# A change to a kernel

A Trainium2 kernel in raw Bass. Each change is traced through the code before it is run; then its result is given, and at the end why.

## The inputs

From the reference program:

~~~python
kernel_name = 'mk_adj_preln_d1_adj_r2_5d5061'
_drawn_inputs = setup_inputs
def setup_inputs(seed: int=0):
    np.random.seed(seed)
    _w = jnp.asarray
    def _rec_inputs():
        import jax
        import jax.numpy as jnp
        _gk = jax.random.key(seed)
        x = -0.0005207 + 1.001 * jax.random.normal(jax.random.fold_in(_gk, 1), (8, 1024, 128), jnp.float32)
        _a = jax.random.bernoulli(jax.random.fold_in(_gk, 2), 0.00195312, (8, 1024, 1024))
        _a = jnp.logical_or(_a, jnp.swapaxes(_a, -1, -2))
        _a = jnp.logical_or(_a, jnp.eye(1024, dtype=bool))
        adj = _a.astype(jnp.int32)
        return (x, adj)
    x, adj = _rec_inputs()
    def _L0_gnn_setup():
        import jax, jax.numpy as jnp
        import numpy as np
        B, N, IN_F, OUT_F, H, NUM_EDGE_TYPES = (16, 256, 128, 128, 8, 50)
        HEAD_DIM = OUT_F // H
        LN_EPS = 1e-05
        key = jax.random.key(seed)
        ks = jax.random.split(key, 8)
        x = jax.random.normal(ks[0], (B, N, IN_F), dtype=jnp.float32)
        adj = jax.random.randint(ks[1], (B, N, N), 0, 2, dtype=jnp.int32)
        edge_types = jax.random.randint(ks[2], (B, N, N), 0, NUM_EDGE_TYPES, dtype=jnp.int32)
        W = jax.random.normal(ks[3], (IN_F, OUT_F), dtype=jnp.float32) / np.sqrt(IN_F)
        a1 = jax.random.normal(ks[4], (HEAD_DIM,), dtype=jnp.float32) / np.sqrt(HEAD_DIM)
        a2 = jax.random.normal(ks[5], (HEAD_DIM,), dtype=jnp.float32) / np.sqrt(HEAD_DIM)
        edge_emb = jax.random.normal(ks[6], (NUM_EDGE_TYPES, H), dtype=jnp.float32) * 0.02
        edge_emb = edge_emb.at[0].set(0.0)
        ln_gamma = jnp.ones((OUT_F,), dtype=jnp.float32)
        ln_beta = jnp.zeros((OUT_F,), dtype=jnp.float32)
        return {'x': x, 'adj': adj, 'edge_types': edge_types, 'W': W, 'a1': a1, 'a2': a2, 'edge_emb': edge_emb, 'ln_gamma': ln_gamma, 'ln_beta': ln_beta}
    _L0_gnn_all = _L0_gnn_setup()
    _L0_gnn_in = {k: v for k, v in _L0_gnn_all.items() if k in ('W', 'a1', 'a2', 'edge_emb', 'ln_gamma', 'ln_beta')}
    del _L0_gnn_all
    return {'x': x, 'adj': adj, 'L0_gnn_W': _L0_gnn_in['W'], 'L0_gnn_a1': _L0_gnn_in['a1'], 'L0_gnn_a2': _L0_gnn_in['a2'], 'L0_gnn_edge_emb': _L0_gnn_in['edge_emb'], 'L0_gnn_ln_gamma': _L0_gnn_in['ln_gamma'], 'L0_gnn_ln_beta': _L0_gnn_in['ln_beta']}
def setup_inputs(seed=0):
    import zlib
    import numpy as np
    out = dict(_drawn_inputs(seed))
    spreads = {'L0_gnn_ln_gamma': (1.0, 0.2), 'L0_gnn_ln_beta': (0.0, 0.1)}
    factors = {'L0_gnn_edge_emb': 32.15}
    for name, (base, spread) in spreads.items():
        noise = np.random.default_rng([zlib.crc32(name.encode()), seed]).standard_normal(out[name].shape)
        drawn = base * np.exp(spread * noise) if base else spread * noise
        out[name] = jnp.asarray(drawn.astype(out[name].dtype))
    for name, factor in factors.items():
        out[name] = (out[name] * factor).astype(out[name].dtype)
    return out
~~~

## The kernel

This version passes the check below. Lines that stand in the diff are not repeated here, as marked.

~~~python
import numpy as np
import concourse.bass as bass
from concourse import mybir
from contextlib import ExitStack
F32 = mybir.dt.float32
BF16 = mybir.dt.bfloat16
FP8 = mybir.dt.float8e4
U32 = mybir.dt.uint32
U8 = mybir.dt.uint8
ALU = mybir.AluOpType
ACT = mybir.ActivationFunctionType
AX = mybir.AxisListType
def gat_block(nc, x, adj, W, a1, a2, edge_emb, gamma, beta, out):
    Bn, N, F = x.shape
    H = edge_emb.shape[1]
    DH = F // H
    P = 128
    T = N // P
    R = 4
    K = T // R
    V = DH + 1
    C = 2 * V
    PARTS = 3
    CP = PARTS * C
    PITCH = 128
    BANK = 512
    NG = 4
    SLOPE = 0.2
    EPS = 1e-5
    BIG = float(2 ** 60)
    RHO_CAP = 100.0
    DVE_UNITS = [2, 1, 1, 1, 1, 1, 1, 2]
    DVE_G = sum(DVE_UNITS)
    ACT_G = H * T - DVE_G
    s1_rows = nc.dram_tensor("s1_rows", (2, H, N), F32, kind="Internal").ap()
    ctx = ExitStack()
    with ctx:
        def sb(name, shape, dt):
            return ctx.enter_context(nc.sbuf_tensor(name, shape, dt))
        def pb(name, shape, dt):
            return ctx.enter_context(nc.psum_tensor(name, shape, dt))
# ... lines 42 to 48 stand in the diff
        w_s = sb("w_s", [P, 2 * H], F32)
        edge = sb("edge", [P, H], F32)
        gam = sb("gam", [P, F], F32)
        bet = sb("bet", [P, F], F32)
        x_ln = sb("x_ln", [P, T, F], F32)
# ... lines 54 to 67 stand in the diff
        sT = sb("sT", [H, N], F32)
        smax = sb("smax", [2 * H, 1], F32)
        smax_diag = sb("smax_diag", [2 * H, H], F32)
        m_bc = sb("m_bc", [P, H], F32)
        expo = sb("expo", [P, 3, T, H], F32)
# ... lines 73 to 80 stand in the diff
        sumg = [sb(f"sumg{p}", [P, T, H, C], F32) for p in range(2)]
        summ = [sb(f"summ{p}", [P, T, H * V], F32) for p in range(2)]
        lone = sb("lone", [P, T], F32)
        num = sb("num", [P, T * H, V], F32)
        rden = sb("rden", [P, T * H], F32)
# ... lines 86 to 100 stand in the diff
        x_res_ld = sem("x_res_ld")
        adj_ld = sem("adj_ld")
        s1_st = sem("s1_st")
        s1bc_ld = [sem(f"s1bc_ld{q}") for q in range(H // 2)]
        out_st = sem("out_st")
        ident_zero = sem("ident_zero")
        consts = sem("consts")
        waits_met = sem("waits_met")
        ws_prod = sem("ws_prod")
# ... lines 110 to 118 stand in the diff
        hrep_done = sem("hrep_done")
        s_ps = sem("s_ps")
        sT_ps = sem("sT_ps")
        s_kept = sem("s_kept")
        thr_done = sem("thr_done")
        wsum_done = sem("wsum_done")
        sT_done = sem("sT_done")
        smax_done = sem("smax_done")
        diag_done = sem("diag_done")
        m_ps = sem("m_ps")
        m_done = sem("m_done")
# ... lines 130 to 139 stand in the diff
        gen_act = sem("gen_act")
        gen_dve = sem("gen_dve")
        g_done = sem("g_done")
        acc_done = sem("acc_done")
        sumg_done = sem("sumg_done")
        mterm_ps = sem("mterm_ps")
        summ_done = sem("summ_done")
        p_sub = sem("p_sub")
        p_lone = sem("p_lone")
        p_rho = sem("p_rho")
        p_add = sem("p_add")
        p_fix = sem("p_fix")
        p_rden = sem("p_rden")
# ... lines 153 to 162 stand in the diff
        p_y = sem("p_y")
        p_out = sem("p_out")
        def nodes(ap2d):
            return ap2d.rearrange("(k p r) f -> p k r f", k=K, p=P)
        def tiles(t):
            return t.rearrange("p (k r) f -> p k r f", k=K)
        def graph(ap, b):
            return ap[b, :, :] if isinstance(b, int) else ap[bass.ds(b, 1), :, :].rearrange("a n f -> (a n) f")
# ... lines 171 to 176 stand in the diff
                batch(i * 2 + 1, 1, True, True)
                batch(i * 2 + 2, 0, True, True)
            batch(Bn - 1, 1, False, True)
        @block.sync
        def _(sp):
            sp.dma_start(x_ln[:, :, :].rearrange("p (k r) f -> p k r f", k=K), nodes(x[0, :, :])).then_inc(x_ln_ld, 16)
            sp.dma_start(w_sb[:, :], W).then_inc(const_ld, 16)
            for c, v in enumerate((a1, a2)):
                sp.dma_start(a12[:, c, :], v.rearrange("(a d) -> a d", a=1).broadcast_to([P, DH])).then_inc(const_ld, 16)
            sp.dma_start(edge[:, :], edge_emb[1:2, :].broadcast_to([P, H])).then_inc(const_ld, 16)
            for t_, v in ((gam, gamma), (bet, beta)):
                sp.dma_start(t_[:, :], v.rearrange("(a d) -> a d", a=1).broadcast_to([P, F])).then_inc(const_ld, 16)
            def scores_out(n, p):
                sp.wait_ge(sT_done, n + 1)
# ... lines 191 to 197 stand in the diff
                        settle(sp)
                    sp.dma_start(s1bc[:, 2 * q:2 * q + 2, :],
                                 s1_rows[p:p + 1, 2 * q:2 * q + 2, :].broadcast_to([P, 2, N])).then_inc(s1bc_ld[q], 16)
            def load_x_ln(n):
                sp.wait_ge(ln_done, n)
# ... lines 203 to 212 stand in the diff
                if front:
                    load_x_ln(b + 1)
                if post:
                    store_out(b - 1)
                load_x_res(b)
                if front:
                    scores_out(b + 1, 1 - p)
            each_batch(sp, batch)
            store_out(Bn - 1)
            sp.wait_ge(out_st, Bn * 16)
        @block.gpsimd
# ... lines 224 to 229 stand in the diff
            for w in wsum:
# ... lines 231 to 279 stand in the diff
                last.then_inc(wh_ps, 1)
# ... lines 281 to 314 stand in the diff
                    head(b, p, h)
# ... lines 316 to 329 stand in the diff
            def gen(b, p, h):
# ... lines 331 to 347 stand in the diff
            def h_rep(n):
                act.wait_ge(hT_done, n + 1)
# ... lines 350 to 421 stand in the diff
                dve.wait_ge(s1bc_ld[h // 2], (b + 1) * 16)
                if not (first and h < NG):
                    dve.wait_ge(acc_done, n - NG + 1)
                settle(dve)
                for j in range(DVE_UNITS[h]):
                    v.tensor_scalar(g8[:, h % NG, j // R, :, j % R], s1bc[:, h, :], thr[p][:, j, h:h + 1], None,
                                    ALU.is_gt, saturate=False).then_inc(gen_dve, 1)
            def mask_g(b, p, h):
                dve.wait_ge(gen_act, b * ACT_G + sum(T - u for u in DVE_UNITS[:h + 1]))
                dve.wait_ge(gen_dve, b * DVE_G + sum(DVE_UNITS[:h + 1]))
                v.tensor_tensor(g[:, h % NG, :, :], g[:, h % NG, :, :], mask[p][:, :, :], ALU.bitwise_and).then_inc(g_done, 1)
            def sum_parts(b, p, h):
                dve.wait_ge(acc_done, b * H + h + 1)
                v.tensor_reduce(sumg[p][:, :, h, :], acc[h % 2][:, :, 0:CP].rearrange("p t (a c) -> p t c a", a=PARTS),
                                axis=AX.X, op=ALU.add).then_inc(sumg_done, 1)
            def sum_mterm(b, p, q):
                dve.wait_ge(mterm_ps, b * (T // 2) + q + 1)
                v.tensor_reduce(summ[p][:, 2 * q:2 * q + 2, :],
                                mps[:, :, 0:PARTS * H * V].rearrange("p t (a c) -> p t c a", a=PARTS),
# ... lines 441 to 447 stand in the diff
                for t in range(T):
                    v.bn_stats(stats[:, t, :], x_ln[:, t, :]).then_inc(ln_stats, 1)
                dve.wait_ge(ln_stats, (n + 1) * T)
# ... lines 451 to 477 stand in the diff
                dve.wait_ge(smax_done, n + 1)
# ... lines 479 to 513 stand in the diff
                sg = sumg[p][:, :, :, :].rearrange("p t h c -> p (t h) c")
                sm = summ[p][:, :, :].rearrange("p t (h c) -> p (t h) c", c=V)
                r = rho[p][:, :, :].rearrange("p t (h a) -> p (t h) a", a=1).broadcast_to([P, T * H, V])
                v.tensor_scalar(lone[:, :], summ[p][:, :, DH], 0.0, None, ALU.is_equal).then_inc(p_lone, 1)
                v.tensor_tensor(num[:, :, :], sg[:, :, 0:V], r, ALU.mult).then_inc(p_rho, 1)
                dve.wait_ge(p_lone, n + 1)
                v.tensor_tensor(sm, sm, sg[:, :, V:C], ALU.subtract).then_inc(p_sub, 1)
                dve.wait_ge(p_rho, n + 1)
                dve.wait_ge(p_sub, n + 1)
                v.tensor_tensor(num[:, :, :], num[:, :, :], sm, ALU.add).then_inc(p_add, 1)
                dve.wait_ge(p_add, n + 1)
                nt = num[:, :, :].rearrange("p (t h) c -> p t (h c)", t=T)
                for t in range(T):
                    v.scalar_tensor_tensor(nt[:, t, :], wsum[p][:, :, :].rearrange("p h c -> p (h c)"), lone[:, t:t + 1],
                                           nt[:, t, :], ALU.mult, ALU.add).then_inc(p_fix, 1)
                dve.wait_ge(p_fix, (n + 1) * T)
                v.reciprocal(rden[:, :], num[:, :, DH]).then_inc(p_rden, 1)
                dve.wait_ge(p_rden, n + 1)
                v.tensor_tensor(agg[:, :, :].rearrange("p t (h c) -> p (t h) c", c=DH), num[:, :, 0:DH],
                                rden[:, :].rearrange("p (q a) -> p q a", a=1).broadcast_to([P, T * H, DH]),
                                ALU.mult).then_inc(p_agg, 1)
            def out_stats(n):
                dve.wait_ge(p_agg, n + 1)
                for t in range(T):
                    v.bn_stats(stats2[:, t, :], agg[:, t, :]).then_inc(p_stats, 1)
                dve.wait_ge(p_stats, (n + 1) * T)
# ... lines 540 to 568 stand in the diff
                                w_sb[:, :].rearrange("p (h d) -> p h d", h=H),
                                a12[:, c:c + 1, :].broadcast_to([P, H, DH]), ALU.mult).then_inc(ws_prod, 1)
            dve.wait_ge(ws_prod, 2)
            v.tensor_reduce(w_s[:, :], wa_prod[:, :, :].rearrange("p c (h d) -> p (c h) d", h=H), axis=AX.X,
                            op=ALU.add).then_inc(ws_done, 1)
# ... lines 574 to 591 stand in the diff
                    if h:
# ... lines 593 to 600 stand in the diff
                            out_stats(b - 1)
                        if h == 1:
                            out_norm(b - 1)
# ... lines 604 to 622 stand in the diff
            combine(Bn - 1, 1)
            out_stats(Bn - 1)
            out_norm(Bn - 1)
            out_elu(Bn - 1)
_INS = ['x', 'adj', 'L0_gnn_W', 'L0_gnn_a1', 'L0_gnn_a2', 'L0_gnn_edge_emb', 'L0_gnn_ln_gamma', 'L0_gnn_ln_beta']
def kernel(**inputs):
    import concourse.bacc as _bacc
    from concourse.bass_utils import run_bass_kernel_spmd as _run
    nc = _bacc.Bacc("TRN2", target_bir_lowering=False, num_devices=1)
    arrays, args = {}, []
    for name in _INS:
        a = np.ascontiguousarray(inputs[name])
        arrays[f"in_{name}_dram"] = a
        args.append(nc.dram_tensor(f"in_{name}_dram", a.shape, mybir.dt.from_np(a.dtype), kind="ExternalInput").ap())
    o = nc.dram_tensor("out_0_dram", inputs['x'].shape, F32, kind="ExternalOutput").ap()
    gat_block(nc, *args, o)
    r = _run(nc, [arrays], core_ids=[0])
    return r.results[0]["out_0_dram"]
~~~

## The check

Each version is built for the chip and then run in the instruction-level simulator with its race detector on. The run must end, and the outputs must be finite and agree with the reference within bounds. A version can fail by a data race, a semaphore race, a deadlock, NaN or inf, wrong values, a read of memory that it has not written, or a refusal by the build. The simulator fills memory that was never written with NaN and refuses most reads of bytes that still belong to an earlier tile.

## Change 1, to the kernel above

~~~diff
--- before.py
+++ after.py
@@ -42,7 +42,8 @@
         def sem(name):
             return ctx.enter_context(nc.semaphore(name))
         ident = sb("ident", [P, P], F32)
-        ones = sb("ones", [16, P], F32)
+        ones = sb("ones", [2 * H, P], F32)
+        minus_half = sb("minus_half", [P, T], F32)
         w_sb = sb("w_sb", [P, F], F32)
         a12 = sb("a12", [P, 2, DH], F32)
         wa_prod = sb("wa_prod", [P, 2, F], F32)
@@ -54,14 +55,13 @@
         x_res = sb("x_res", [P, T, F], F32)
         stats = sb("stats", [P, T, 6], F32)
         mv = sb("mv", [P, T, 2], F32)
+        var = sb("var", [P, T], F32)
         rs = sb("rs", [P, T], F32)
-        rs_t = sb("rs_t", [P, T], F32)
         xn = sb("xn", [P, T, F], F32)
         hT = sb("hT", [P, N], F32)
         hsum = sb("hsum", [P, 1], F32)
         hsum_rep = sb("hsum_rep", [P, P], F32)
-        s1n = sb("s1n", [P, T, H], F32)
-        s2n = sb("s2n", [P, T, H], F32)
+        sn = sb("sn", [P, T, 2 * H], F32)
         thr = [sb(f"thr{p}", [P, T, H], F32) for p in range(2)]
         bigs2 = [sb(f"bigs2{p}", [P, T, H], F32) for p in range(2)]
         wsum = [sb(f"wsum{p}", [P, H, V], F32) for p in range(2)]
@@ -73,8 +73,7 @@
         bd = sb("bd", [P, 2, T, H], F32)
         rho = [sb(f"rho{p}", [P, T, H], F32) for p in range(2)]
         s1bc = sb("s1bc", [P, H, N], F32)
-        xf = sb("xf", [P, T * H, C], F32)
-        xp = [sb(f"xp{p}", [P, T, H, PARTS, C], BF16) for p in range(2)]
+        xp = [sb(f"xp{p}", [P, T, H, PARTS, C], F32) for p in range(2)]
         adj8 = sb("adj8", [P, T, N], U8)
         mask = [sb(f"mask{p}", [P, K, N], U32) for p in range(2)]
         g = sb("g", [P, NG, K, N], U32)
@@ -86,15 +85,17 @@
         agg = sb("agg", [P, T, F], F32)
         stats2 = sb("stats2", [P, T, 6], F32)
         mv2 = sb("mv2", [P, T, 2], F32)
+        var2 = sb("var2", [P, T], F32)
         rs2 = sb("rs2", [P, T], F32)
-        rs2_t = sb("rs2_t", [P, T], F32)
         e_out = sb("e_out", [P, T, F], F32)
-        y = sb("y", [P, T, F], F32)
         acc = [pb(f"acc{q}", [P, T, PITCH], F32) for q in range(2)]
         mps = pb("mps", [P, 2, BANK], F32)
         fps = pb("fps", [P, 2 * BANK], F32)
+        mps_flat = mps[:, :, :].rearrange("p a c -> p (a c)")
         g8 = g[:, :, :, :].bitcast(FP8).rearrange("p n k (i r) -> p n k i r", r=R)
         mask8 = [m[:, :, :].bitcast(FP8).rearrange("p k (i r) -> p k i r", r=R) for m in mask]
+        xp16 = [q[:, :, :, :, :].bitcast(BF16).rearrange("p t h a (c w) -> p t h a c w", w=2)[:, :, :, :, :, 1]
+                for q in xp]
         adj_w = adj8[:, :, :].bitcast(F32)
         const_ld = sem("const_ld")
         x_ln_ld = sem("x_ln_ld")
@@ -110,9 +111,8 @@
         ws_done = sem("ws_done")
         ln_stats = sem("ln_stats")
         ln_mv = sem("ln_mv")
-        ln_ln = sem("ln_ln")
-        ln_rs0 = sem("ln_rs0")
-        ln_newton = sem("ln_newton")
+        ln_var = sem("ln_var")
+        ln_rs = sem("ln_rs")
         ln_done = sem("ln_done")
         hT_ps = sem("hT_ps")
         hT_done = sem("hT_done")
@@ -130,10 +130,8 @@
         expo_step = sem("expo_step")
         exp_done = sem("exp_done")
         wh_ps = sem("wh_ps")
-        xf_done = sem("xf_done")
-        hi_done = sem("hi_done")
+        values_done = sem("values_done")
         rest1 = sem("rest1")
-        mid_done = sem("mid_done")
         xp_done = sem("xp_done")
         mask_ps = sem("mask_ps")
         mask_done = sem("mask_done")
@@ -153,10 +151,8 @@
         p_agg = sem("p_agg")
         p_stats = sem("p_stats")
         p_mv = sem("p_mv")
-        p_ln = sem("p_ln")
-        p_rs0 = sem("p_rs0")
-        p_newton = sem("p_newton")
-        p_norm = sem("p_norm")
+        p_var = sem("p_var")
+        p_rs = sem("p_rs")
         p_gam = sem("p_gam")
         p_z = sem("p_z")
         p_exp = sem("p_exp")
@@ -171,6 +167,8 @@
         block = ctx.enter_context(nc.Block())
         def settle(eng):
             eng.sem_inc(waits_met, 1)
+        def is_zero(n):
+            return isinstance(n, int) and n == 0
         def each_batch(eng, batch):
             batch(0, 0, True, False)
             with eng.Fori(0, Bn // 2 - 1) as i:
@@ -191,7 +189,7 @@
                 sp.dma_start(s1_rows[p, :, :], sT[:, :]).then_inc(s1_st, 16)
                 sp.wait_ge(s1_st, (n + 1) * 16)
                 for q in range(H // 2):
-                    if not (isinstance(n, int) and n == 0):
+                    if not is_zero(n):
                         sp.wait_ge(gen_act, (n - 1) * ACT_G + ACT_G - sum(T - u for u in DVE_UNITS[2 * q + 2:]))
                         settle(sp)
                         sp.wait_ge(gen_dve, (n - 1) * DVE_G + sum(DVE_UNITS[:2 * q + 2]))
@@ -203,10 +201,10 @@
                 sp.dma_start(tiles(x_ln[:, :, :]), nodes(graph(x, n))).then_inc(x_ln_ld, 16)
             def store_out(n):
                 sp.wait_ge(p_out, n + 1)
-                sp.dma_start(nodes(graph(out, n)), tiles(y[:, :, :])).then_inc(out_st, 16)
+                sp.dma_start(nodes(graph(out, n)), tiles(x_res[:, :, :])).then_inc(out_st, 16)
             def load_x_res(n):
-                if not (isinstance(n, int) and n == 0):
-                    sp.wait_ge(p_y, n)
+                if not is_zero(n):
+                    sp.wait_ge(out_st, n * 16)
                 sp.dma_start(tiles(x_res[:, :, :]), nodes(graph(x, n))).then_inc(x_res_ld, 16)
             scores_out(0, 0)
             def batch(b, p, front, post):
@@ -224,6 +222,7 @@
         def _(pool):
             pool.memset(ident[:, :], 0.0).then_inc(ident_zero, 1)
             pool.memset(ones[:, :], 1.0).then_inc(consts, 1)
+            pool.memset(minus_half[:, :], -0.5).then_inc(consts, 1)
             pool.wait_ge(ident_zero, 1)
             pool.affine_select(out=ident[:, :], in_=ident[:, :], compare_op=ALU.not_equal, fill=1.0, base=0,
                                pattern=[[-1, P]], channel_multiplier=1).then_inc(consts, 1)
@@ -231,49 +230,62 @@
                 pool.memset(w[:, :, DH:V], float(N)).then_inc(consts, 1)
             def load_adj(n):
                 pool.dma_start(tiles(adj8[:, :, :]), nodes(graph(adj, n))).then_inc(adj_ld, 16)
+            def inverse_roots(n, var_done, var_, rs_, done):
+                pool.wait_ge(var_done, n + 1)
+                pool.tensor_tensor(rs_[:, :], var_[:, :], minus_half[:, :], ALU.pow).then_inc(done, 1)
             load_adj(0)
-            pool.wait_ge(mask_ps, K)
-            load_adj(1)
-            with pool.Fori(2, Bn) as n:
-                pool.wait_ge(mask_ps, n * K)
-                load_adj(n)
+            pool.wait_ge(consts, 5)
+            inverse_roots(0, ln_var, var, rs, ln_rs)
+            def batch(b, p, front, post):
+                if front:
+                    pool.wait_ge(mask_ps, (b + 1) * K)
+                    load_adj(b + 1)
+                if post:
+                    inverse_roots(b - 1, p_var, var2, rs2, p_rs)
+                if front:
+                    inverse_roots(b + 1, ln_var, var, rs, ln_rs)
+            each_batch(pool, batch)
+            inverse_roots(Bn - 1, p_var, var2, rs2, p_rs)
         @block.tensor
         def _(pe):
-            pe.wait_ge(consts, 4)
+            pe.wait_ge(consts, 5)
             def mask_transpose(n, k):
-                if k == 0:
+                if k:
+                    pe.wait_ge(mask_done, n * K + k)
+                else:
                     pe.wait_ge(adj_ld, (n + 1) * 16)
-                    if not (isinstance(n, int) and n == 0):
-                        pe.wait_ge(xf_done, n)
-                else:
-                    pe.wait_ge(mask_done, n * K + k)
-                for t in range(T):
-                    last = nc.tensor.transpose(fps[:, t * P:(t + 1) * P], adj_w[:, t, k * P:(k + 1) * P], ident[:, :])
+                    if not is_zero(n):
+                        pe.wait_ge(summ_done, n * (T // 2))
+                for t in range(T):
+                    last = nc.tensor.transpose(mps_flat[:, t * P:(t + 1) * P], adj_w[:, t, k * P:(k + 1) * P], ident[:, :])
                 last.then_inc(mask_ps, 1)
             def h_transpose(n):
                 pe.wait_ge(ln_done, n + 1)
-                pe.wait_ge(mask_done, (n + 1) * K)
+                if not is_zero(n):
+                    pe.wait_ge(values_done, n * 4)
                 for t in range(T):
                     last = nc.tensor.transpose(fps[:, t * P:(t + 1) * P], xn[:, t, :], ident[:, :])
                 last.then_inc(hT_ps, 1)
             def scores(n):
                 pe.wait_ge(hT_done, n + 1)
-                if isinstance(n, int) and n == 0:
-                    pe.wait_ge(ws_done, 1)
-                else:
-                    pe.wait_ge(summ_done, n * (T // 2))
-                for t in range(T):
-                    nc.tensor.matmul(mps[:, 0, t * 2 * H:(t + 1) * 2 * H], hT[:, t * P:(t + 1) * P], w_s[:, :],
+                if is_zero(n):
+                    pe.wait_ge(ws_done, 2)
+                for t in range(T):
+                    nc.tensor.matmul(fps[:, t * 2 * H:(t + 1) * 2 * H], hT[:, t * P:(t + 1) * P], w_s[:, :],
                                      start=True, stop=True)
                 pe.wait_ge(hrep_done, n + 1)
-                nc.tensor.matmul(mps[:, 0, P:2 * P], hsum_rep[:, :], w_sb[:, :], start=True, stop=True).then_inc(s_ps, 1)
-                for c in range(2):
-                    last = nc.tensor.matmul(fps[0:2 * H, c * BANK:(c + 1) * BANK], w_s[:, :],
-                                            hT[:, c * BANK:(c + 1) * BANK], start=True, stop=True)
+                nc.tensor.matmul(fps[:, P:2 * P], hsum_rep[:, :], w_sb[:, :], start=True, stop=True).then_inc(s_ps, 1)
+            def scores_by_row(n):
+                pe.wait_ge(s_kept, (n + 1) * 2)
+                pe.wait_ge(wsum_done, n + 1)
+                for t in range(T):
+                    last = nc.tensor.transpose(fps[0:2 * H, t * P:(t + 1) * P], sn[:, t, :], ident[:, :])
                 last.then_inc(sT_ps, 1)
-            def max_and_values(n):
+            def largest(n):
                 pe.wait_ge(diag_done, n + 1)
-                nc.tensor.matmul(mps[:, 1, 0:H], ones[:, :], smax_diag[:, :], start=True, stop=True).then_inc(m_ps, 1)
+                nc.tensor.matmul(fps[:, 0:H], ones[:, :], smax_diag[:, :], start=True, stop=True).then_inc(m_ps, 1)
+            def node_values(n):
+                pe.wait_ge(m_done, n + 1)
                 for t in range(T):
                     last = nc.tensor.matmul(fps[:, t * F:(t + 1) * F], hT[:, t * P:(t + 1) * P], w_sb[:, :],
                                             start=True, stop=True)
@@ -281,34 +293,37 @@
             def head(b, p, h):
                 n = b * H + h
                 pe.wait_ge(g_done, n + 1)
-                if h >= 2 or not (isinstance(b, int) and b == 0):
+                if h >= 2 or not is_zero(b):
                     pe.wait_ge(sumg_done, n - 1)
                 settle(pe)
                 for t in range(T):
                     for j in range(T):
-                        last = nc.tensor.matmul(acc[h % 2][:, t, 0:CP], g8[:, h % NG, j // R, t * P:(t + 1) * P, j % R],
-                                                xp[p][:, j, h, :, :].rearrange("p a c -> p (a c)"),
+                        last = nc.tensor.matmul(acc[h % 2][:, t, 0:CP].rearrange("p (a c) -> p a c", a=PARTS),
+                                                g8[:, h % NG, j // R, t * P:(t + 1) * P, j % R],
+                                                xp16[p][:, j, h, :, :],
                                                 start=(j == 0), stop=(j == T - 1))
                 last.then_inc(acc_done, 1)
             def mterm(b, p, q):
                 if q:
                     pe.wait_ge(summ_done, b * (T // 2) + q)
                 else:
-                    pe.wait_ge(m_done, b + 1)
+                    pe.wait_ge(mask_done, (b + 1) * K)
                 settle(pe)
                 for c in range(2):
                     t = 2 * q + c
                     for j in range(T):
                         last = nc.tensor.matmul(mps[:, c, 0:PARTS * H * V],
                                                 mask8[p][:, j // R, t * P:(t + 1) * P, j % R],
-                                                xp[p][:, j, :, :, V:C].rearrange("p h a c -> p a h c"),
+                                                xp16[p][:, j, :, :, V:C].rearrange("p h a c -> p a h c"),
                                                 start=(j == 0), stop=(j == T - 1))
                 last.then_inc(mterm_ps, 1)
+            h_transpose(0)
+            scores(0)
+            scores_by_row(0)
+            largest(0)
+            node_values(0)
             for k in range(K):
                 mask_transpose(0, k)
-            h_transpose(0)
-            scores(0)
-            max_and_values(0)
             def batch(b, p, front, post):
                 pe.wait_ge(xp_done, b + 1)
                 for h in range(H):
@@ -316,14 +331,18 @@
                     if h < T // 2:
                         mterm(b, p, h)
                     if front:
-                        if h < K:
-                            mask_transpose(b + 1, h)
+                        if h == 1:
+                            h_transpose(b + 1)
+                        elif h == 2:
+                            scores(b + 1)
                         elif h == 3:
-                            h_transpose(b + 1)
+                            scores_by_row(b + 1)
                         elif h == 4:
-                            scores(b + 1)
+                            largest(b + 1)
+                            mask_transpose(b + 1, 0)
                         elif h == 5:
-                            max_and_values(b + 1)
+                            node_values(b + 1)
+                            mask_transpose(b + 1, 1)
             each_batch(pe, batch)
         @block.scalar
         def _(act):
@@ -331,17 +350,14 @@
                 n = b * H + h
                 first = isinstance(b, int) and b == 0
                 act.wait_ge(s1bc_ld[h // 2], (b + 1) * 16)
+                if h == 0:
+                    act.wait_ge(thr_done, (b + 1) * 2)
                 if not (first and h < NG):
                     act.wait_ge(acc_done, n - NG + 1)
                 settle(act)
                 for j in range(DVE_UNITS[h], T):
                     nc.scalar.activation(g8[:, h % NG, j // R, :, j % R], s1bc[:, h, :], ACT.Relu,
                                          bias=bigs2[p][:, j, h:h + 1], scale=BIG, saturate=False).then_inc(gen_act, 1)
-            def ln_log(n):
-                act.wait_ge(ln_mv, (n + 1) * (T + 1))
-                nc.scalar.activation(rs_t[:, :], rs[:, :], ACT.Ln).then_inc(ln_ln, 1)
-                act.wait_ge(ln_ln, n + 1)
-                nc.scalar.activation(rs_t[:, :], rs_t[:, :], ACT.Exp, scale=-0.5).then_inc(ln_rs0, 1)
             def h_out(n):
                 act.wait_ge(hT_ps, n + 1)
                 nc.scalar.activation(hT[:, :], fps[:, :], ACT.Relu, accum_out=hsum[:, :]).then_inc(hT_done, 1)
@@ -350,72 +366,42 @@
                 nc.scalar.activation(hsum_rep[:, :], hsum[:, :].broadcast_to([P, P]), ACT.Copy).then_inc(hrep_done, 1)
             def rows_out(n):
                 act.wait_ge(sT_ps, n + 1)
-                if not (isinstance(n, int) and n == 0):
+                if not is_zero(n):
                     act.wait_ge(s1_st, n * 16)
                 nc.scalar.activation(sT[:, :], fps[0:H, :], ACT.Copy).then_inc(sT_done, 1)
             def exps(n, p):
                 act.wait_ge(expo_step, (n + 1) * 4)
                 nc.scalar.activation(bd[:, :, :, :], expo[:, 0:2, :, :], ACT.Exp).then_inc(exp_done, 1)
                 nc.scalar.activation(rho[p][:, :, :], expo[:, 2, :, :], ACT.Exp).then_inc(exp_done, 1)
-            def part(n, p, which, after, done):
-                act.wait_ge(after, n + 1 if which else (n + 1) * 4)
-                nc.scalar.activation(xp[p][:, :, :, which, :].rearrange("p t h c -> p (t h) c"), xf[:, :, :],
-                                     ACT.Copy).then_inc(done, 1)
-            def out_log(n):
-                act.wait_ge(p_mv, (n + 1) * (T + 1))
-                nc.scalar.activation(rs2_t[:, :], rs2[:, :], ACT.Ln).then_inc(p_ln, 1)
-                act.wait_ge(p_ln, n + 1)
-                nc.scalar.activation(rs2_t[:, :], rs2_t[:, :], ACT.Exp, scale=-0.5).then_inc(p_rs0, 1)
             def out_exp(n):
-                act.wait_ge(p_z, n + 1)
+                act.wait_ge(p_z, (n + 1) * T)
                 nc.scalar.activation(e_out[:, :, :], agg[:, :, :], ACT.Exp, bias=1.0).then_inc(p_exp, 1)
-            ln_log(0)
             h_out(0)
             h_rep(0)
             rows_out(0)
             exps(0, 0)
-            part(0, 0, 0, xf_done, hi_done)
-            part(0, 0, 1, rest1, mid_done)
-            act.wait_ge(thr_done, 2)
             gen(0, 0, 0)
+            gen(0, 0, 1)
             def batch(b, p, front, post):
                 for h in range(H):
-                    if post:
-                        if h == 1:
-                            out_log(b - 1)
-                        if h == 2:
-                            out_exp(b - 1)
-                    if front:
-                        if h == 3:
-                            ln_log(b + 1)
-                            h_out(b + 1)
-                            h_rep(b + 1)
-                        if h == 5:
-                            rows_out(b + 1)
-                        if h == 6:
-                            exps(b + 1, 1 - p)
-                            part(b + 1, 1 - p, 0, xf_done, hi_done)
-                        if h == 7:
-                            part(b + 1, 1 - p, 1, rest1, mid_done)
-                            act.wait_ge(thr_done, (b + 2) * 2)
-                            gen(b + 1, 1 - p, 0)
-                    if h < H - 1:
-                        gen(b, p, h + 1)
+                    if front and h == 2:
+                        h_out(b + 1)
+                        h_rep(b + 1)
+                    if front and h == 4:
+                        rows_out(b + 1)
+                    if h < H - 2:
+                        gen(b, p, h + 2)
+                    elif front:
+                        gen(b + 1, 1 - p, h + 2 - H)
+                    if post and h == 2:
+                        out_exp(b - 1)
+                    if front and h == 5:
+                        exps(b + 1, 1 - p)
             each_batch(act, batch)
-            out_log(Bn - 1)
             out_exp(Bn - 1)
         @block.vector
         def _(dve):
             v = nc.vector
-            def newton(step, n, r, var, t2):
-                v.tensor_tensor(t2, r, r, ALU.mult).then_inc(step, 1)
-                dve.wait_ge(step, n * 4 + 1)
-                v.tensor_tensor(t2, t2, var, ALU.mult).then_inc(step, 1)
-                dve.wait_ge(step, n * 4 + 2)
-                v.tensor_scalar(t2, t2, -0.5, 1.5, ALU.mult, ALU.add).then_inc(step, 1)
-                dve.wait_ge(step, n * 4 + 3)
-                v.tensor_tensor(r, r, t2, ALU.mult).then_inc(step, 1)
-                dve.wait_ge(step, n * 4 + 4)
             def gen(b, p, h):
                 n = b * H + h
                 first = isinstance(b, int) and b == 0
@@ -441,7 +427,7 @@
                                 axis=AX.X, op=ALU.add).then_inc(summ_done, 1)
             def mask_out(n, p, k):
                 dve.wait_ge(mask_ps, n * K + k + 1)
-                v.tensor_scalar(mask[p][:, k, :], fps[:, :].bitcast(U32), 3, None,
+                v.tensor_scalar(mask[p][:, k, :], mps_flat.bitcast(U32), 3, None,
                                 ALU.logical_shift_left).then_inc(mask_done, 1)
             def ln_in(n):
                 dve.wait_ge(x_ln_ld, (n + 1) * 16)
@@ -451,27 +437,26 @@
                 settle(dve)
                 for t in range(T):
                     v.bn_aggr(mv[:, t, :], stats[:, t, :]).then_inc(ln_mv, 1)
-                dve.wait_ge(ln_mv, n * (T + 1) + T)
-                v.tensor_scalar(rs[:, :], mv[:, :, 1], EPS, None, ALU.add).then_inc(ln_mv, 1)
+                dve.wait_ge(ln_mv, (n + 1) * T)
+                v.tensor_scalar(var[:, :], mv[:, :, 1], EPS, None, ALU.add).then_inc(ln_var, 1)
             def ln_out(n):
-                dve.wait_ge(ln_rs0, n + 1)
-                newton(ln_newton, n, rs_t[:, :], rs[:, :], stats[:, :, 0])
-                if not (isinstance(n, int) and n == 0):
+                dve.wait_ge(ln_rs, n + 1)
+                if not is_zero(n):
                     dve.wait_ge(hT_ps, n)
                 for t in range(T):
-                    last = v.tensor_scalar(xn[:, t, :], x_ln[:, t, :], mv[:, t, 0:1], rs_t[:, t:t + 1],
+                    last = v.tensor_scalar(xn[:, t, :], x_ln[:, t, :], mv[:, t, 0:1], rs[:, t:t + 1],
                                            ALU.subtract, ALU.mult)
                 last.then_inc(ln_done, 1)
             def keep_scores(n, p):
                 dve.wait_ge(s_ps, n + 1)
-                s = mps[:, 0, 0:2 * H * T].rearrange("p (t c) -> p t c", t=T)
-                v.tensor_tensor(s2n[:, :, :], s[:, :, H:2 * H],
+                s = fps[:, 0:2 * H * T].rearrange("p (t c) -> p t c", t=T)
+                v.tensor_tensor(sn[:, :, H:2 * H], s[:, :, H:2 * H],
                                 edge[:, :].rearrange("p (a h) -> p a h", a=1).broadcast_to([P, T, H]), ALU.add).then_inc(s_kept, 1)
-                v.tensor_copy(s1n[:, :, :], s[:, :, 0:H]).then_inc(s_kept, 1)
-                v.tensor_copy(wsum[p][:, :, 0:DH], mps[:, 0, P:2 * P].rearrange("p (h c) -> p h c", h=H)).then_inc(wsum_done, 1)
+                v.tensor_copy(sn[:, :, 0:H], s[:, :, 0:H]).then_inc(s_kept, 1)
+                v.tensor_copy(wsum[p][:, :, 0:DH], fps[:, P:2 * P].rearrange("p (h c) -> p h c", h=H)).then_inc(wsum_done, 1)
                 dve.wait_ge(s_kept, (n + 1) * 2)
-                v.tensor_scalar(thr[p][:, :, :], s2n[:, :, :], -1.0, None, ALU.mult).then_inc(thr_done, 1)
-                v.tensor_scalar(bigs2[p][:, :, :], s2n[:, :, :], BIG, None, ALU.mult).then_inc(thr_done, 1)
+                v.tensor_scalar(thr[p][:, :, :], sn[:, :, H:2 * H], -1.0, None, ALU.mult).then_inc(thr_done, 1)
+                v.tensor_scalar(bigs2[p][:, :, :], sn[:, :, H:2 * H], BIG, None, ALU.mult).then_inc(thr_done, 1)
             def row_max(n):
                 dve.wait_ge(sT_done, n + 1)
                 v.reduce_max(smax[:, :], fps[0:2 * H, :], axis=AX.X).then_inc(smax_done, 1)
@@ -479,35 +464,32 @@
                 v.tensor_scalar(smax_diag[:, :], ident[0:2 * H, H:2 * H], smax[:, 0:1], None, ALU.mult).then_inc(diag_done, 1)
             def exponents(n):
                 dve.wait_ge(m_ps, n + 1)
-                v.tensor_tensor(m_bc[:, :], mps[:, 1, 0:H], edge[:, :], ALU.add).then_inc(m_done, 1)
+                v.tensor_copy(m_bc[:, :], fps[:, 0:H]).then_inc(m_done, 1)
                 dve.wait_ge(m_done, n + 1)
                 m = m_bc[:, :].rearrange("p (a h) -> p a h", a=1).broadcast_to([P, T, H])
-                if not (isinstance(n, int) and n == 0):
+                if not is_zero(n):
                     dve.wait_ge(exp_done, n * 2)
-                v.tensor_tensor(expo[:, 0, :, :], s2n[:, :, :], m, ALU.subtract).then_inc(expo_step, 1)
-                v.tensor_tensor(expo[:, 2, :, :], s1n[:, :, :], m, ALU.add).then_inc(expo_step, 1)
+                v.tensor_tensor(expo[:, 0, :, :], sn[:, :, H:2 * H], m, ALU.subtract).then_inc(expo_step, 1)
+                v.tensor_tensor(expo[:, 2, :, :], sn[:, :, 0:H], m, ALU.add).then_inc(expo_step, 1)
                 dve.wait_ge(expo_step, n * 4 + 2)
                 v.tensor_scalar(expo[:, 1, :, :], expo[:, 0, :, :], SLOPE, None, ALU.mult).then_inc(expo_step, 1)
                 v.tensor_scalar(expo[:, 2, :, :], expo[:, 2, :, :], RHO_CAP, 1.0 - SLOPE, ALU.min, ALU.mult).then_inc(expo_step, 1)
-            def values(n):
+            def values(n, p):
                 dve.wait_ge(wh_ps, n + 1)
-                if not (isinstance(n, int) and n == 0):
-                    dve.wait_ge(xp_done, n)
                 dve.wait_ge(exp_done, n * 2 + 2)
                 wh = fps[:, :].rearrange("p (q c) -> p q c", c=DH)
+                q = xp[p][:, :, :, 0, :].rearrange("p t h c -> p (t h) c")
                 for c in range(2):
                     f = bd[:, c, :, :].rearrange("p t (h a) -> p (t h) a", a=1)
-                    v.tensor_tensor(xf[:, :, c * V:c * V + DH], wh, f.broadcast_to([P, T * H, DH]), ALU.mult).then_inc(xf_step, 1)
-                    last = v.tensor_copy(xf[:, :, c * V + DH:(c + 1) * V], f)
-                    last.then_inc(xf_done, 1) if False else last.then_inc(xf_step, 1)
-            def split1(n, p):
-                dve.wait_ge(hi_done, n + 1)
-                v.tensor_tensor(xf[:, :, :], xf[:, :, :], xp[p][:, :, :, 0, :].rearrange("p t h c -> p (t h) c"),
-                                ALU.subtract).then_inc(rest1, 1)
-            def split2(n, p):
-                dve.wait_ge(mid_done, n + 1)
-                v.tensor_tensor(xp[p][:, :, :, 2, :].rearrange("p t h c -> p (t h) c"), xf[:, :, :],
-                                xp[p][:, :, :, 1, :].rearrange("p t h c -> p (t h) c"), ALU.subtract).then_inc(xp_done, 1)
+                    v.tensor_tensor(q[:, :, c * V:c * V + DH], wh, f.broadcast_to([P, T * H, DH]), ALU.mult).then_inc(values_done, 1)
+                    v.tensor_copy(q[:, :, c * V + DH:(c + 1) * V], f).then_inc(values_done, 1)
+            def split(n, p):
+                w = [xp[p][:, :, :, a, :].rearrange("p t h c -> p (t h) c") for a in range(PARTS)]
+                up = [xp16[p][:, :, :, a, :].rearrange("p t h c -> p (t h) c") for a in range(PARTS)]
+                dve.wait_ge(values_done, (n + 1) * 4)
+                v.tensor_tensor(w[1], w[0], up[0], ALU.subtract).then_inc(rest1, 1)
+                dve.wait_ge(rest1, n + 1)
+                v.tensor_tensor(w[2], w[1], up[1], ALU.subtract).then_inc(xp_done, 1)
             def combine(n, p):
                 dve.wait_ge(sumg_done, (n + 1) * H)
                 dve.wait_ge(summ_done, (n + 1) * (T // 2))
@@ -540,29 +522,24 @@
                 settle(dve)
                 for t in range(T):
                     v.bn_aggr(mv2[:, t, :], stats2[:, t, :]).then_inc(p_mv, 1)
-                dve.wait_ge(p_mv, n * (T + 1) + T)
-                v.tensor_scalar(rs2[:, :], mv2[:, :, 1], EPS, None, ALU.add).then_inc(p_mv, 1)
+                dve.wait_ge(p_mv, (n + 1) * T)
+                v.tensor_scalar(var2[:, :], mv2[:, :, 1], EPS, None, ALU.add).then_inc(p_var, 1)
             def out_norm(n):
-                dve.wait_ge(p_rs0, n + 1)
-                newton(p_newton, n, rs2_t[:, :], rs2[:, :], stats2[:, :, 0])
-                for t in range(T):
-                    v.tensor_scalar(agg[:, t, :], agg[:, t, :], mv2[:, t, 0:1], rs2_t[:, t:t + 1],
-                                    ALU.subtract, ALU.mult).then_inc(p_norm, 1)
-                dve.wait_ge(p_norm, (n + 1) * T)
-                gb = [c[:, :].rearrange("p (a f) -> p a f", a=1).broadcast_to([P, T, F]) for c in (gam, bet)]
-                v.tensor_tensor(agg[:, :, :], agg[:, :, :], gb[0], ALU.mult).then_inc(p_gam, 1)
-                dve.wait_ge(p_gam, n + 1)
-                v.tensor_tensor(agg[:, :, :], agg[:, :, :], gb[1], ALU.add).then_inc(p_z, 1)
+                for t in range(T):
+                    v.scalar_tensor_tensor(agg[:, t, :], agg[:, t, :], mv2[:, t, 0:1], gam[:, :], ALU.subtract,
+                                           ALU.mult).then_inc(p_gam, 1)
+                dve.wait_ge(p_rs, n + 1)
+                dve.wait_ge(p_gam, (n + 1) * T)
+                for t in range(T):
+                    v.scalar_tensor_tensor(agg[:, t, :], agg[:, t, :], rs2[:, t:t + 1], bet[:, :], ALU.mult,
+                                           ALU.add).then_inc(p_z, 1)
             def out_elu(n):
-                dve.wait_ge(p_z, n + 1)
+                dve.wait_ge(p_z, (n + 1) * T)
                 dve.wait_ge(x_res_ld, (n + 1) * 16)
-                if not (isinstance(n, int) and n == 0):
-                    dve.wait_ge(out_st, n * 16)
-                v.scalar_tensor_tensor(y[:, :, :], agg[:, :, :], -1.0, x_res[:, :, :], ALU.max, ALU.add).then_inc(p_y, 1)
+                v.scalar_tensor_tensor(x_res[:, :, :], agg[:, :, :], -1.0, x_res[:, :, :], ALU.max, ALU.add).then_inc(p_y, 1)
                 dve.wait_ge(p_y, n + 1)
                 dve.wait_ge(p_exp, n + 1)
-                v.scalar_tensor_tensor(y[:, :, :], e_out[:, :, :], 1.0, y[:, :, :], ALU.min, ALU.add).then_inc(p_out, 1)
-            xf_step = xf_done
+                v.scalar_tensor_tensor(x_res[:, :, :], e_out[:, :, :], 1.0, x_res[:, :, :], ALU.min, ALU.add).then_inc(p_out, 1)
             dve.wait_ge(const_ld, 6 * 16)
             for c in range(2):
                 v.tensor_tensor(wa_prod[:, c, :].rearrange("p (h d) -> p h d", h=H),
@@ -574,18 +551,21 @@
             v.tensor_scalar(bet[:, :], bet[:, :], -1.0, None, ALU.add).then_inc(ws_done, 1)
             dve.wait_ge(ws_done, 2)
             ln_in(0)
-            for k in range(K):
-                mask_out(0, 0, k)
             ln_out(0)
             keep_scores(0, 0)
             row_max(0)
             exponents(0)
-            values(0)
-            split1(0, 0)
-            split2(0, 0)
             gen(0, 0, 0)
+            values(0, 0)
+            split(0, 0)
+            for k in range(K):
+                mask_out(0, 0, k)
             def batch(b, p, front, post):
                 for h in range(H):
+                    if front and h == 3:
+                        keep_scores(b + 1, 1 - p)
+                    if front and h == 5:
+                        exponents(b + 1)
                     if h < H - 1:
                         gen(b, p, h + 1)
                     mask_g(b, p, h)
@@ -593,8 +573,6 @@
                         sum_parts(b, p, h - 1)
                     if 0 < h <= T // 2:
                         sum_mterm(b, p, h - 1)
-                    if front and h < K + 1 and h:
-                        mask_out(b + 1, 1 - p, h - 1)
                     if post:
                         if h == 0:
                             combine(b - 1, 1 - p)
@@ -604,19 +582,18 @@
                         if h == 3:
                             out_elu(b - 1)
                     if front:
-                        if h == 2:
+                        if h == 0:
                             ln_in(b + 1)
-                        if h == 3:
+                        if h == 1:
                             ln_out(b + 1)
-                        if h == 5:
-                            keep_scores(b + 1, 1 - p)
+                        if h == 4:
                             row_max(b + 1)
+                        if h in (5, 6):
+                            mask_out(b + 1, 1 - p, h - 5)
                         if h == 6:
-                            exponents(b + 1)
-                            values(b + 1)
+                            values(b + 1, 1 - p)
                         if h == 7:
-                            split1(b + 1, 1 - p)
-                            split2(b + 1, 1 - p)
+                            split(b + 1, 1 - p)
                             gen(b + 1, 1 - p, 0)
                 sum_parts(b, p, H - 1)
             each_batch(dve, batch)
~~~

### Trace

1. Hunks in order.
   - Buffers: `ones` stays [16,128]; `minus_half`, `var`, `var2`, `sn` are new. `xf`, `y`, `s1n`, `s2n`, `rs_t`, `rs2_t` go. `xp` becomes F32, with `xp16` as the upper-half BF16 view.
   - Semaphores: `ln_var`, `ln_rs`, `p_var`, `p_rs`, `values_done` are new.
   - SP: output leaves from `x_res`; its load waits `out_st`.
   - Pool: `inverse_roots` by `ALU.pow`; `each_batch` replaces its loop.
   - PE: mask transposes go to `mps`, scores and maximum to `fps`; `scores_by_row` transposes `sn`.
   - ACT: logs and parts go; gens run two heads ahead.
   - DVE: newton goes, `values` and `split` are rewritten, order changes.

2. Space. `xp` per slot was 8*8*3*34*2 = 13056 B and becomes 26112 B, so two add 26112 B. `xf` gives back 64*34*4 = 8704 B and `y` 4096 B. Growth is about 13.5 KB. Total per partition: `s1bc` 32768, `g` 4*2*1024*4 = 32768, `mask` 16384, `adj8` 8192, `xp` 52224, `sumg` 2*8704 = 17408, `summ` 2*8*136*4 = 8704, `num` 4352. The 4096 B buffers x_ln, x_res, xn, hT, sT, agg, e_out give 28672. The small ones are ident, ones, hsum_rep, w_sb, gam, bet at 512 each (3072), wa_prod 1024, wsum 1088, bd 512, expo 768, thr/bigs2/rho 1536, sn 512, and about 1.2 KB more. The sum is near 211000 B. The limit is about 208 KiB = 212992 B, so bytes are needed.

3. Exact bytes. Large: 32768+32768+16384+8192+52224+17408+8704+4352+28672 = 201472. Then: ident, ones, w_sb, gam, bet, hsum_rep 3072; a12 2*16*4 = 128; wa_prod 1024; w_s 64; edge 32; minus_half 32; stats 192, mv 64, var 32, rs 32; hsum 4; sn 512; thr 512, bigs2 512; wsum 2*8*17*4 = 1088; smax 4; smax_diag 32; m_bc 32; expo 768; bd 512; rho 512; lone 32; rden 256; stats2 192, mv2 64, var2 32, rs2 32. These add to 9768. Total 211240, below about 212,800 by about 1,600 B; padding the few 4-byte tensors to 32 B changes little. It fits, if the reserve is 16 KiB.

4. PSUM: `acc` 2*8*128*4 = 8192 B, `mps` 4096, `fps` 4096: 16384 B, all eight banks. Each `t` region of `acc` is 512 B with 102 columns, groups run in sequence. Unchanged.

5. Pool pow: are operands legal? Inputs `var`, `minus_half`, output `rs`, all SBUF F32 [128,8]. `minus_half` is written by a memset counted in `consts`. Increments are ones, minus_half, affine_select, two `wsum` memsets = 5; `pool.wait_ge(consts, 5)` is met. The Trainium skill does not say whether pow is offered there; nothing printed forbids it.

6. WAR on `rs`: Pool writes rs(n+1) after `ln_var` n+2, which DVE increments after ln_out(n) in order. DVE reads of rs in `ln_out` close with `ln_done`, and does Pool observe it? `ln_in(n+1)` contains `ln_stats` and `ln_mv` waits following ln_out(n) by nearly a whole batch on the in-order DVE queue, and its completion follows. `var` rewrite by DVE for n+1 follows `dve.wait_ge(ln_rs, n + 1)`. For `rs2`, `p_var` follows out_norm the same way, through `p_z`, waited in `out_elu`.

7. Pool cycle? In batch b: wait mask_ps(b+1)*K, adj load, p_var(b-1), then ln_var(b+1). First, b=0: mask_ps 2 comes from the prologue. Pool then waits ln_var 2; DVE gives it at h=0. Middle, b=1: DVE h=0 runs combine(0), ln_in(2); h=1 runs `out_stats(0)`, `out_norm(0)` then `ln_out(2)`. Pool needs mask_ps 4, from the PE at h=4,5 of batch 0; p_var(0) comes with out_stats at h=1, before ln_rs(2) is needed. `out_norm` waits p_rs after p_var. No cycle.

8. Does PE/DVE order hold? Prologue PE: h_transpose needs ln_done; scores need `ws_done` 2. scores_by_row needs s_kept 2 and wsum_done; DVE keep_scores(0) provides them. `fps` columns 0:128 are overwritten after s_kept and wsum_done: closed. fps[0:16] written, `rows_out` copies [0:8], then `row_max` waits sT_done: no bank overlap. `largest` waits diag_done, which follows row_max. `node_values` waits m_done, after the fps read. Then mask transposes to `mps`, while DVE runs gen, values, split, mask_out(0,0,0). k=1 waits mask_done 1. Closed.

9. Steady PE: head(b,h) needs g_done from mask_g(b,h). At h=1, h_transpose(b+1) needs ln_done, issued by DVE h=1 after mask_g(1): needs Pool and earlier PE work. `values_done` (b+1)*4 guards `fps`. h=2: scores needs hT_done, from ACT at h=2 before gen(b,4). ACT at h=1 gens head 3 (n-NG free). At h=2 gen(b,4) waits acc_done of head 0. DVE keep_scores at h=3 start needs s_ps from PE h=2 after head 2: mask_g(2) done earlier. h=3: scores_by_row needs s_kept: given. ACT h=4 rows_out needs PE h=3, needing head 3 and mterm 3; DVE mask_g(3) needs gen_act of head 3, issued at ACT h=1. mterm(3) needs summ_done b*4+3, given at DVE h=3. Fine.

10. h=4: DVE gen(5), mask_g(4), sum_parts(3), sum_mterm(3), row_max waits sT_done, then smax. PE h=4: head 4, largest, then mask_transpose(b+1,0) waits adj_ld, summ_done (b+1)*4. DVE h=5 start: exponents waits m_ps, then gen 6, mask_g 5, sum_parts(4), mask_out 0. PE h=5: head 5, node_values (m_done), mask_transpose 1 waits mask_done: DVE reaches mask_out 0 at h=5 after sum_parts(4), needing acc 4 only. ACT h=5: gen(b,7) waits acc_done of head 3, then exps needs expo_step. DVE h=6: mask_out 1, values. Closed.

11. ACT gen(b+1,0) at h=6 waits s1bc_ld[0], thr_done and acc_done head 4. SP: scores_out waits sT_done, then for q=3 gen_act of all batch b, including gen 7 at ACT h=5, and q=0 gen_act through head 1. The q slices are in order: q=0 is first. ACT h=7 gen(b+1,1) uses q=0. DVE gen(b+1,0) at h=7 likewise. q=3 waits gen_dve of head 7, issued DVE h=6. But gen_act now includes later increments: threshold for q=1 is exact prefix, in-order ACT. Fine.

12. SP `load_x_res(b)` waits out_st b*16 after store_out(b-1), which waits p_out(b-1) at DVE h=3; scores_out(b+1) follows, needed at h=6 and later. At b=0 no cycle. out_elu(b-1) needs x_res_ld b*16: load_x_res(b-1) issued in the previous batch. Closed.

13. `mask` slot reuse: mask_out(b+1,1-p) at h=5,6 against mask_g(b-1) on DVE, and mterm(b-1) on PE, covered by mask_ps issued later by PE. `xp` reuse by values(b+1,1-p): read by head(b-1,7), and DVE waited acc_done. Is `bigs2[1-p]` rewritten at h=3 of b while ACT gens of b-1 read? Mask_g waited for all gen_act. `exps` rewrites `bd` for b+1 after expo_step, whose issue follows DVE values(b) in order with waits. `rho[1-p]` rewritten at ACT h=5 of b; combine(b-1) read it at h=0, ordered by p_rho waits before expo_step.

14. Values: `up[0]` is the upper 16 bits, truncation; w[1] = w0 minus it exactly, w[2] likewise; 8 bits per part give 24. `xp16` index 1 of little-endian is the upper half. `m_bc` drops the edge add because `sn` s2 already contains it; rows H:2H of the transpose feed the max. `ones` [16,P] times diag picks these. `sT` rows 0:8 are s1, without edge. ELU: bet minus 1, exp bias 1, as before; out_norm: ((agg-mean)*gam)*rs+bet equal. e_out reading vs `agg` rewriting by combine(b): out_elu waited p_exp.

15. A moving operand of element step 2: `acc` output of 3 by 34 and a [P,3,34] moving view match. `mterm` view is `p a h c`, steps 68, 204, 2: four dimensions with the partition, legal as before. `split` reads F32 and BF16 in SBUF; strided (t h) merges: t step 816, h step 102 F32, 8*102 = 816. Closed. In `values`, q's write precedes its dependent read by `values_done`.

16. Forecast: the riskiest new access is PE's `mps` mask transpose over sums, closed by `pe.wait_ge(summ_done, n * (T // 2))`; residual doubt rests on Pool's pow and the 1752 B margin.

Verdict before the run: it passes the check (chance of passing: 77 in 100).

### Result

The version failed with a data race.

~~~text
RaceCondition: Single-core race (core 0)
READ(mask0) without proper synchronization with prior op WRITE(mask0) which is DVE instruction #51, but this READ is only synchronized with DVE instructions through #50.
Prior Instruction I-3572 : DVE TensorScalarPtr wait:S[mask_ps]>=2 out=[dt.uint32@mask0_set+1024:[[2048, 128], [1, 1024]]] in=[dt.uint32@mps_set:[[1024, 128], [1, 1024]], 3] op0=AluOpType.logical_shift_left reverse0=False op1=AluOpType.bypass reverse1=False apply_transpose=False is_tensor_scalar_addr=False is_scalar_tensor_tensor=False is_tensor_tensor_scan=False negate_second_output=False  update:S[mask_done]++1
Current Instruction I-3578 : DVE TensorTensor wait:S[gen_dve]>=2 out=[dt.uint32@g_set:[[8192, 128], [1, 2048]]] in=[dt.uint32@g_set:[[8192, 128], [1, 2048]], dt.uint32@mask0_set:[[2048, 128], [1, 2048]]] op=AluOpType.bitwise_and  update:S[g_done]++1
~~~

## Trying a fix

The READ of `mask0` is the `bitwise_and` of `mask_g(0, 0, 0)`; the WRITE, DVE instruction #51, is `mask_out(0, 0, 1)`: it waits `mask_ps` >= 2 and writes at offset 1024. `mask_g` waits only for `gen_act` and `gen_dve`; its `gen_dve` >= 2 counts the two units of `gen(0, 0, 0)`. The change moved the prologue's `mask_out` loop behind `gen` and `split`, so no later DVE completion is awaited before the read. #50, by its place `mask_out(0, 0, 0)`, is covered: PE waited for `mask_done` 1 before raising `mask_ps` to 2. In later graphs `split` waits for `values_done`, raised behind both mask writes. A repair can make the first mask reader wait for `mask_done`. `mask_g` at head 0 is that reader in every batch, so the wait there does not rest on prologue order.

~~~diff
--- before.py
+++ after.py
@@ -414,4 +414,6 @@
                                     ALU.is_gt, saturate=False).then_inc(gen_dve, 1)
             def mask_g(b, p, h):
+                if h == 0:
+                    dve.wait_ge(mask_done, (b + 1) * K)
                 dve.wait_ge(gen_act, b * ACT_G + sum(T - u for u in DVE_UNITS[:h + 1]))
                 dve.wait_ge(gen_dve, b * DVE_G + sum(DVE_UNITS[:h + 1]))
~~~

At head 0 of graph b exactly (b + 1) * K mask writes have been issued earlier on DVE, so the wait is met without PE needing anything later from DVE. The next increments come at heads 5 and 6, after the wait, so no count is ambiguous. No bytes are added. The remaining risk is a second fault hidden so far: Pool's `pow`, the strided views of `xp16`, or a similar unobserved write in the reordered batches. Chance of passing: 83 in 100.

The patched version passed the check.

The pass confirms that the missing wait was the whole of what the check objected to: `pow` and the `xp16` views raised no message, though the patched version was not run on a chip. The patch cures the fault and gives up no part of the change. Behind batch 0 the wait repeats an order that `split` already gives. One `dve.wait_ge(mask_done, K)` after the prologue's `mask_out` loop would serve too.

## Why change 1 failed

A write's earlier place in DVE's queue does not show that it has completed: the check asks that a later read there follow an explicit drain or a wait that covers the write, by its own completion or by that of an instruction behind it. The message reports that no such wait was made, and the Trainium skill's Vector engine page says that the pipeline flush does not make a same-engine read after a write safe.

Before the change, `h_transpose` held `pe.wait_ge(mask_done, (n + 1) * K)`. Through `hT_ps`, `hT_done` and `s_ps`, which `keep_scores` awaits, it covered both mask writes for DVE. The old prologue also ran `mask_out` before `ln_out`, so DVE's waits on its own later instructions, such as those on `ln_newton` and `s_kept`, covered them too. Placing the loop behind `split` left no such wait between it and the first `mask_g`.

Harm on a chip is not run and unclear. The page measures stale tails without a semaphore, but says one intervening DVE op removes it; `gen(0, 0, 1)` is such an op here.

The trace in hindsight. Step 13 went wrong. It treated "`mask` slot reuse" only as overwriting against old readers, and did not ask what orders the new write before `mask_g` reads it. Step 8 listed "gen, values, split, mask_out(0,0,0)" and ended "Closed" after checking only `mask_done` 1 on PE; the DVE reader was not visited. Step 7 also misplaces `out_stats(0)`: its line stands directly under `combine(b - 1, 1 - p)` in the `h == 0` branch, so it runs at h=0 and not at h=1. Its `p_var` increment therefore comes earlier, and the step's finding of no cycle stands.

The removed wait in `h_transpose`, the moved prologue loop and the two waits of `mask_g` were all printed.

Step 16 accordingly named a `mps` access as riskiest. The space sum of step 3 recounts to 211240 B.

To carry over. When a change removes a wait on another engine or moves a producer later in its own queue, check each same-engine reader for a wait that still follows the producer's completion, in the prologue separately from the steady loop.
